# A change to a kernel

A Trainium2 kernel in raw Bass. Each change is traced through the code before it is run; then its result is given, and at the end why.

## The inputs

The reference program's inputs, by name, type and shape:

~~~text
L0_attn_x: float32 [8, 512, 128]
L0_attn_time_maa_x: float32 [1, 1, 128]
L0_attn_time_maa: float32 [4, 1, 1, 128]
L0_attn_time_maa_w1: float32 [128, 128]
L0_attn_time_maa_w2: float32 [4, 128, 32]
L0_attn_time_decay: float32 [1, 1, 128]
L0_attn_time_decay_w1: float32 [64, 128]
L0_attn_time_decay_w2: float32 [128, 64]
L0_attn_time_aaaaa: float32 [1, 1, 128]
L0_attn_time_aaa_w1: float32 [16, 128]
L0_attn_time_aaa_w2: float32 [128, 16]
L0_attn_time_kkk_w1: float32 [16, 128]
L0_attn_time_kkk_w2: float32 [128, 16]
L0_attn_gate_w1: float32 [128, 128]
L0_attn_gate_w2: float32 [128, 128]
L0_attn_time_misc_a: float32 [1, 1, 128]
L0_attn_ma_w1: float32 [16, 128]
L0_attn_ma_w2: float32 [128, 16]
L0_attn_time_misc_k: float32 [1, 1, 128]
L0_attn_mk_w1: float32 [16, 128]
L0_attn_mk_w2: float32 [128, 16]
L0_attn_receptance: float32 [128, 128]
L0_attn_key_w: float32 [128, 128]
L0_attn_value: float32 [128, 128]
L0_attn_output: float32 [128, 128]
L0_attn_ln_w: float32 [128]
L0_attn_ln_b: float32 [128]
L0_attn_time_faaaa: float32 [128]
L0_ffn_Wr: float32 [48, 128]
L0_ffn_W1: float32 [48, 4, 128, 128]
L0_ffn_b1: float32 [48, 4, 128]
L0_ffn_W2: float32 [48, 4, 128, 32]
L0_ffn_b2: float32 [48, 4, 32]
L1_attn_Wq: float32 [256, 128]
L1_attn_Wk: float32 [256, 128]
L1_attn_Wv: float32 [128, 128]
L1_attn_Wo: float32 [128, 128]
L1_ffn_Wg: float32 [128, 8]
L1_ffn_W1: float32 [8, 128, 512]
L1_ffn_b1: float32 [8, 512]
L1_ffn_W2: float32 [8, 512, 128]
L1_ffn_b2: float32 [8, 128]
L2_attn_qkv_w: float32 [128, 384]
L2_attn_qkv_b: float32 [384]
L2_attn_out_w: float32 [128, 128]
L2_attn_out_b: float32 [128]
L2_attn_g_attn: float32 [128]
L2_attn_b_attn: float32 [128]
L2_attn_g1: float32 [128]
L2_attn_b1: float32 [128]
L2_attn_g2: float32 [128]
L2_attn_b2: float32 [128]
L2_attn_w_ctx: float32 [128, 128]
L2_attn_w_x: float32 [128, 128]
L2_attn_b_inl: float32 [128]
L2_attn_ff_w1: float32 [128, 512]
L2_attn_ff_b1: float32 [512]
L2_attn_ff_w2: float32 [512, 128]
L2_attn_ff_b2: float32 [128]
L2_ffn_w1_w: float32 [512, 128]
L2_ffn_w1_s: float32 [512]
L2_ffn_w2_w: float32 [512, 128]
L2_ffn_w2_s: float32 [512]
L2_ffn_h1_w: float32 [512, 512]
L2_ffn_h1_s: float32 [512]
L2_ffn_h2_w: float32 [512, 512]
L2_ffn_h2_s: float32 [512]
L2_ffn_w3_w: float32 [128, 512]
L2_ffn_w3_s: float32 [128]
L3_attn_W_in: float32 [128, 812]
L3_attn_W_out: float32 [256, 128]
L3_attn_dt_bias: float32 [4]
L3_attn_B_bias: float32 [4, 128]
L3_attn_C_bias: float32 [4, 128]
L3_attn_B_norm_w: float32 [128]
L3_attn_C_norm_w: float32 [128]
L3_attn_D: float32 [4]
L3_ffn_Wq: float32 [128, 128]
L3_ffn_Wk: float32 [128, 128]
L3_ffn_Wv: float32 [128, 128]
L3_ffn_Wo: float32 [128, 128]
L3_ffn_Wff: float32 [128, 128]
~~~

## The kernel

This version passes the check below. Parts that the changes do not touch are left out, as marked.

~~~python
from contextlib import ExitStack
import numpy as np
import concourse.bass as bass
from concourse import mybir
F32 = mybir.dt.float32
BF16 = mybir.dt.bfloat16
U32 = mybir.dt.uint32
I32 = mybir.dt.int32
ALU = mybir.AluOpType
ACT = mybir.ActivationFunctionType
AX = mybir.AxisListType
B, T, C = 8, 512, 128
NT = B * T
NB = T // 128
# ... lines 15 to 17 left out
def sems(nc, ctx, tag, names, lanes=1):
    made = {n: [nc.alloc_semaphore(f"{tag}_{n}{a}") for a in range(lanes)] for n in names.split()}
    ctx.callback(clear, nc, [s for lane in made.values() for s in lane])
    return made if lanes > 1 else {n: s[0] for n, s in made.items()}
# ... lines 22 to 24 left out
def norm_phase(nc, K, layer, src="X", dst="XN", gain=None, shift=None):
    X, XN, cst = K[src], K[dst], K["cst"]
    L = 4
    with ExitStack() as ctx:
        S = sems(nc, ctx, f"n{layer}", "mean cent sq var std rstd gained xn", L)
        ps = ctx.enter_context(nc.psum_tensor(f"n{layer}_ps", [128, 2 * L, T], F32))
# ... lines 31 to 67 left out
        def _(act):
            with act.Fori(0, B // L) as i:
# ... lines 70 to 78 left out
                for a in range(L):
                    act.wait_ge(S["std"][a], i + 1)
                    act.activation(sq[:, a, :], sq[:, a, :], ACT.Exp, scale=-0.5).then_inc(S["rstd"][a], 1)
def rwkv_pre_phase(nc, K):
    XN, cst, W, Qd = K["XN"], K["cst"], K["w0"], K["Qd"]
    KK, EW, BB, KV, VV, RR, BON, GG = range(8)
    with ExitStack() as ctx:
        S = sems(nc, ctx, "rp", "diff xxx mixps mix delta xf lowps lowr low hips hev kksq z "
                 "lateps a ma mk nrm az ez lz w ew wm km f1 f2 k2 kn rn kkn b vps v k3 rk bonps q stored", LANES)
        ps = ctx.enter_context(nc.psum_tensor("rp_ps", [128, LANES, 4, T], F32))
        sb = lambda name, n: ctx.enter_context(nc.sbuf_tensor("rp_" + name, [128, LANES, n, T], F32))
# ... lines 90 to 222 left out
        def _(act):
            with act.Fori(0, IT) as i:
# ... lines 225 to 245 left out
                for a in range(LANES):
# ... lines 247 to 249 left out
                    act.activation(t[:, a, 1, :], t[:, a, 1, :], ACT.Exp, scale=-1.0).then_inc(S["ez"][a], 1)
                    act.wait_ge(S["nrm"][a], i + 1)
                    act.activation(xf[:, a, 1, :], xf[:, a, 1, :], ACT.Exp, scale=-0.5).then_inc(S["rn"][a], 1)
# ... lines 253 to 268 left out
def scan_and_experts_phase(nc, K):
    cst, Xt, Acc, IDX, WGT = K["cst"], K["Xt"], K["Acc"], K["IDX"], K["WGT"]
    w1d, w2d, b1d, b2d = K["A"]["e_w1"], K["A"]["e_w2"], K["A"]["e_b1"], K["A"]["e_b2"]
    Qd, Yd = K["Qd"], K["Yd"]
    H, N = 16, 8
# ... lines 274 to 277 left out
    EL = E // IT
    EG = EL // LANES
    with ExitStack() as ctx:
        S = sems(nc, ctx, "rs", "loaded vk steps yprod y stored", LANES)
        zeroed = sems(nc, ctx, "rs", "zeroed")["zeroed"]
        F = [sems(nc, ctx, f"rsf{n}", "folded", LANES)["folded"] for n in range(2)]
# ... lines 284 to 296 left out
        before = ctx.enter_context(nc.sbuf_tensor("rs_before", [128, N, N], F32))
        outer = ctx.enter_context(nc.sbuf_tensor("rs_outer", [128, N, N], F32))
        X = sems(nc, ctx, "ex", "w xg idx fetched tps xgt hps h yps y added", EL)
        biases = sems(nc, ctx, "exb", "biases")["biases"]
        tps = ctx.enter_context(nc.psum_tensor("ex_tps", [128, 2, T], F32))
        hps = ctx.enter_context(nc.psum_tensor("ex_hps", [128, EG, S4, CAP], F32))
        yps = ctx.enter_context(nc.psum_tensor("ex_yps", [128, 2, 512], F32))
# ... lines 304 to 331 left out
        def _(g):
# ... lines 333 to 355 left out
            def outputs(i, a):
# ... lines 357 to 365 left out
                for half, step in ((4, 0), (2, 1), (1, 2)):
                    out = yt if half == 1 else yp[:, :, :, 0:half]
                    if step:
                        g.wait_ge(F[step - 1][a], i + 1)
                    if half == 1:
                        out = yt.unsqueeze(3)
                    g.tensor_tensor(out, yp[:, :, :, 0:half], yp[:, :, :, half:2 * half],
                                    ALU.add).then_inc(S["y"][a] if half == 1 else F[step][a], 1)
            def fetch(i, a):
                for e in range(a * EG, (a + 1) * EG):
                    g.wait_ge(X["added"][e], 16 * i)
                    g.nop(nofuse=True)
                    g.tensor_copy(idx[:, e:e + 1], IDX[:, bass.ds(i * EL + e, 1)]).then_inc(X["idx"][e], 1)
                for e in range(a * EG, (a + 1) * EG):
                    g.wait_ge(X["tps"][e], i)
                    g.wait_ge(X["idx"][e], i + 1)
                    g.nop(nofuse=True)
# ... lines 383 to 385 left out
            def add(i, e):
# ... lines 387 to 391 left out
                g.nop(nofuse=True)
# ... lines 393 to 448 left out
        def _(v):
# ... lines 450 to 454 left out
            with v.Fori(0, IT) as i:
                for a in range(LANES):
# ... lines 457 to 461 left out
                    for t in range(CH):
# ... lines 463 to 473 left out
                        v.tensor_reduce(r[:], prod[:, 0], AX.X, ALU.add).then_inc(chain, 1)
# ... lines 475 to 490 left out
                    v.nop().then_inc(S["steps"][a], 1)
        @block.scalar
        def _(act):
            act.wait_ge(biases, 16)
            with act.Fori(0, IT) as i:
                for a in range(LANES):
# ... lines 497 to 511 left out
                    for e in group:
                        act.wait_ge(X["yps"][e], i + 1)
                        act.wait_ge(X["added"][e], 16 * i)
                        act.activation(ye[:, e, :], yps[:, e % 2, 0:C], ACT.Copy,
                                       scale=WGT[:, bass.ds(i * EL + e, 1)]).then_inc(X["y"][e], 1)
# ... lines 517 to 520 left out
def rwkv_out_phase(nc, K):
    SX, cst, W, Qd, Yd = K["SX"], K["cst"], K["w0"], K["Qd"], K["Yd"]
# ... lines 523 to 525 left out
    with ExitStack() as ctx:
        S = sems(nc, ctx, "ro", "loaded mean cent sq var std rstd yn ynb yb o sps s", L)
        ps = ctx.enter_context(nc.psum_tensor("ro_ps", [128, L, 2, T], F32))
# ... lines 529 to 556 left out
        def _(act):
            with act.Fori(0, IT) as i:
# ... lines 559 to 565 left out
                for a in range(L):
                    act.wait_ge(S["std"][a], i + 1)
                    act.activation(sq[:, a, :], sq[:, a, :], ACT.Exp, scale=-0.5).then_inc(S["rstd"][a], 1)
# ... lines 569 to 586 left out
def route_phase(nc, K):
    XN, cst, W, Xt, Acc, LOG = K["XN"], K["cst"], K["w0"], K["Xt"], K["Acc"], K["LOG"]
    IT = B // 2
    Xv = Xt.rearrange("(b j p) c -> b p j c", p=128, j=NB)
    with ExitStack() as ctx:
        S = sems(nc, ctx, "rt", "xs logps logit tps tok stored", 2)
        P = sems(nc, ctx, "rtp", "zero zeroed blank")
        lps = ctx.enter_context(nc.psum_tensor("rt_lps", [128, 2, T], F32))
        tps = ctx.enter_context(nc.psum_tensor("rt_tps", [128, 2, NB, C], F32))
# ... lines 596 to 644 left out
def best_eight(v, K, P, r):
    LOG, best, at, top, where = K["LOG"], K["BEST"], K["AT"], K["TOP"], K["WHERE"]
# ... lines 647 to 649 left out
    v.nop(nofuse=True)
    v.max(top[:], LOG[:]).then_inc(P["best"], 1)
    v.wait_ge(P["best"], r + 1)
    v.nop(nofuse=True)
    v.max_index(where[:], top[:], LOG[:]).then_inc(P["at"], 1)
    v.wait_ge(P["at"], r + 1)
    v.nop(nofuse=True)
    v.match_replace(LOG[:], top[:], LOG[:], -3.0e38).then_inc(P["taken"], 1)
    v.tensor_copy(best[:, eight], top[:])
    v.tensor_copy(at[:, eight], where[:]).then_inc(P["kept"], 1)
def choice_phase(nc, K):
    cst, IDX, WGT, best, at = K["cst"], K["IDX"], K["WGT"], K["BEST"], K["AT"]
    H = K["LOG"].shape[0]
    half = lambda a: slice(64 * a, 64 * a + E)
    with ExitStack() as ctx:
        P = sems(nc, ctx, "ch", "atf turned side flipped at2 val first diff gated rows neg e rsum w cols idx")
        tps = ctx.enter_context(nc.psum_tensor("ch_tps", [128, 2, H], F32))
        fps = ctx.enter_context(nc.psum_tensor("ch_fps", [128, 2, E], F32))
        rps = ctx.enter_context(nc.psum_tensor("ch_rps", [E, CAP], F32))
        wps = ctx.enter_context(nc.psum_tensor("ch_wps", [128, E], F32))
# ... lines 670 to 672 left out
        first = ctx.enter_context(nc.sbuf_tensor("ch_first", [128, E], F32))
# ... lines 674 to 692 left out
        def _(act):
            act.wait_ge(P["neg"], 1)
            act.activation(w[:], rps[:], ACT.Exp, bias=small[:, 0:1], accum_out=small[:, 1:2]).then_inc(P["e"], 1)
        @block.vector
        def _(v):
# ... lines 698 to 712 left out
            v.tensor_reduce(small[:, 0:1], rps[:], AX.X, ALU.max, negate=True).then_inc(P["neg"], 1)
# ... lines 714 to 719 left out
def collect_phase(nc, K):
    GX, cst, Acc = K["GX"], K["cst"], K["Acc"]
    Av = Acc.rearrange("(b j p) c -> b p j c", p=128, j=NB)
    with ExitStack() as ctx:
        S = sems(nc, ctx, "co", "loaded tps g", LANES)
        tps = ctx.enter_context(nc.psum_tensor("co_tps", [128, LANES, T], F32))
# ... lines 726 to 750 left out
def choose_phase(nc, K):
    XN, cst, W, Sd, Gd = K["XN"], K["cst"], K["w1"], K["Sd"], K["Gd"]
    IT = B // LANES
    PER = 128 // E1
    with ExitStack() as ctx:
        S = sems(nc, ctx, "ch", "logps score", LANES)
        P = sems(nc, ctx, "chp", "out back thr0 cand count total keep thr gt need eqn off rank ok sel gate stored")
        lps = ctx.enter_context(nc.psum_tensor("ch_lps", [128, LANES, T], F32))
        tot = ctx.enter_context(nc.psum_tensor("ch_tot", [128, 1], F32))
        rows = ctx.enter_context(nc.sbuf_tensor("ch_rows", [E1, NT], F32))
        sc = ctx.enter_context(nc.sbuf_tensor("ch_sc", [128, NT // PER], F32))
# ... lines 762 to 764 left out
        cnt = ctx.enter_context(nc.sbuf_tensor("ch_cnt", [128, 1], F32))
# ... lines 766 to 799 left out
        def _(v):
# ... lines 801 to 803 left out
            for n in range(BITS):
# ... lines 805 to 809 left out
                v.tensor_scalar(m[:, 0, :], sc[:], cand[:, 0:1], None, ALU.is_ge, ALU.add,
                                accum_out=cnt[:]).then_inc(P["count"], 1)
# ... lines 812 to 816 left out
            v.tensor_scalar(m[:, 0, :], sc[:], thr[:, 0:1], None, ALU.is_gt, ALU.add,
                            accum_out=cnt[:]).then_inc(P["count"], 1)
            v.wait_ge(P["total"], BITS + 1)
            v.tensor_scalar(need[:], tot[:], -1.0, float(CAP1), ALU.mult, ALU.add).then_inc(P["need"], 1)
            v.tensor_scalar(m[:, 1, :], sc[:], thr[:, 0:1], None, ALU.is_equal, ALU.add,
                            accum_out=cnt[:]).then_inc(P["eqn"], 1)
# ... lines 823 to 835 left out
def ffn1_phase(nc, K):
    XN, GX, W, Gd = K["XN"], K["GX"], K["w1"], K["Gd"]
    F = 4
    with ExitStack() as ctx:
        S = sems(nc, ctx, "f1", "gates used x")
        H = sems(nc, ctx, "f1h", "ps act yps t", E1)
        w1 = ctx.enter_context(nc.sbuf_tensor("f1_w1s", [128, E1, F * 128], F32))
        w2 = ctx.enter_context(nc.sbuf_tensor("f1_w2s", [128, E1, F, C], F32))
        hps = ctx.enter_context(nc.psum_tensor("f1_hps", [128, F, T], F32))
        yps = ctx.enter_context(nc.psum_tensor("f1_yps", [128, 2, T], F32))
# ... lines 846 to 861 left out
        def _(pe):
            pe.wait_ge(loaded, 32)
            def down(i, e):
# ... lines 865 to 873 left out
            with pe.Fori(0, B) as i:
                for e in range(E1):
# ... lines 876 to 880 left out
                        pe.matmul(hps[:, f, :], w1[:, e, f * 128:(f + 1) * 128], XN[:, bass.ds(i * T, T)],
                                  start=True, stop=True).then_inc(HB[f]["ps"][e], 1)
                    if e:
                        down(i, e - 1)
                down(i, E1 - 1)
        @block.scalar
        def _(act):
            with act.Fori(0, B) as i:
                for e in range(E1):
                    if e >= 2:
                        act.wait_ge(H["yps"][e - 2], i + 1)
                    else:
                        act.wait_ge(H["yps"][e + E1 - 2], i)
                    for f in range(F):
                        act.wait_ge(HB[f]["ps"][e], i + 1)
                        act.activation(h[:, e % 2, f, :], hps[:, f, :], ACT.Gelu,
                                       bias=W("ffb1")[:, e * F + f:e * F + f + 1]).then_inc(HB[f]["act"][e], 1)
        @block.vector
        def _(v):
            with v.Fori(0, B) as i:
                v.wait_ge(S["gates"], 16 * E1 * (i + 1))
                for e in range(E1):
                    out = GX[:, bass.ds(i * T, T)] if e == 0 else t[:]
                    v.wait_ge(H["yps"][e], i + 1)
                    v.scalar_tensor_tensor(out=out, in0=yps[:, e % 2, :], scalar=W("ffb2")[:, e:e + 1],
                                           in1=g[:, e, :], op0=ALU.add, op1=ALU.mult).then_inc(H["t"][e], 1)
                    v.wait_ge(H["t"][e], i + 1)
                    if e:
                        v.tensor_tensor(GX[:, bass.ds(i * T, T)], GX[:, bass.ds(i * T, T)], t[:],
# ... lines 910 to 916 stand in the diff
    L = 4
    IT = B // L
    with ExitStack() as ctx:
        S = sems(nc, ctx, "in", "x2 v0 mean cent sq var std rstd gained n "
                 "x3 mean2 cent2 sq2 var2 std2 rstd2 gained2 n2 out", L)
        small = sems(nc, ctx, "inw", "w")["w"]
        R = sems(nc, ctx, "inr", "pre u t v xs", L)
        HF = sems(nc, ctx, "inf", "ps h used", L)
        ps = ctx.enter_context(nc.psum_tensor("in_ps", [128, L, 2, T], F32))
        sb = lambda name, *n: ctx.enter_context(nc.sbuf_tensor("in_" + name, [128, L, *n, T], F32))
        x2, xs, vel, tmp, u, h = sb("x2"), sb("xs"), sb("vel"), sb("tmp"), sb("u"), sb("h", 2)
        step_x = ctx.enter_context(nc.sbuf_tensor("in_step_x", [128, 128], F32))
        block = ctx.enter_context(nc.Block())
        def row(i, a):
            return bass.ds((i * L + a) * T, T)
        @block.tensor
        def _(pe):
            with pe.Fori(0, IT) as i:
                for a in range(L):
                    pe.wait_ge(S["x2"][a], i + 1)
                    pe.wait_ge(S["out"][a], i)
                    pe.matmul(ps[:, a, 0, :], cst("mean"), x2[:, a, :], start=True, stop=True).then_inc(S["mean"][a], 1)
                for a in range(L):
                    pe.wait_ge(S["sq"][a], i + 1)
                    pe.matmul(ps[:, a, 1, :], cst("mean"), u[:, a, :], start=True, stop=True).then_inc(S["var"][a], 1)
                for k in range(ITERS):
                    for a in range(L):
                        if k:
                            pe.wait_ge(R["u"][a], i * ITERS + k)
# ... lines 946 to 976 left out
        def _(act):
            with act.Fori(0, IT) as i:
# ... lines 979 to 984 left out
                for a in range(L):
                    act.wait_ge(S["std"][a], i + 1)
                    act.activation(tmp[:, a, :], tmp[:, a, :], ACT.Exp, scale=-0.5).then_inc(S["rstd"][a], 1)
# ... lines 988 to 998 left out
                for a in range(L):
                    act.wait_ge(S["std2"][a], i + 1)
                    act.activation(tmp[:, a, :], tmp[:, a, :], ACT.Exp, scale=-0.5).then_inc(S["rstd2"][a], 1)
# ... lines 1002 to 1059 left out
def split_phase(nc, K, tag, src, wq, wk, wv, tiles, dim, bias=None, qscale=1.0):
    X, VA, Pd = K[src], K["VA"], K["Pd"]
    H = 16
    D = VA.shape[-1] - 1
    N = 2 * tiles
    with ExitStack() as ctx:
        S = sems(nc, ctx, tag, "xs vps v ones")
        U = [sems(nc, ctx, f"{tag}{a}", "ps f hi r1 mid lo stored", N) for a in range(1)][0]
        ps = ctx.enter_context(nc.psum_tensor(tag + "_ps", [128, N, T], F32))
        vps = ctx.enter_context(nc.psum_tensor(tag + "_vps", [128, NB, C], F32))
# ... lines 1070 to 1075 left out
        def _(pe):
            with pe.Fori(0, B) as i:
                for n in range(N):
                    pe.wait_ge(U["f"][n], i)
                    w = (wq if n < tiles else wk)[:, (n % tiles) * 128:(n % tiles + 1) * 128]
                    pe.matmul(ps[:, n, :], w, X[:, bass.ds(i * T, T)], start=True, stop=True).then_inc(U["ps"][n], 1)
# ... lines 1082 to 1087 left out
        def _(act):
            with act.Fori(0, B) as i:
                for n in range(N):
                    act.wait_ge(U["ps"][n], i + 1)
                    act.wait_ge(U["r1"][n], i)
                    act.activation(f[:, n, :], ps[:, n, :], ACT.Identity, scale=qscale if n < tiles else 1.0,
                                   bias=0.0 if bias is None else bias[:, n:n + 1]).then_inc(U["f"][n], 1)
                    act.wait_ge(U["f"][n], i + 1)
                    act.wait_ge(U["stored"][n], 16 * i)
                    act.activation(p[:, n, 0, :], f[:, n, :], ACT.Copy).then_inc(U["hi"][n], 1)
                for n in range(N):
                    act.wait_ge(U["r1"][n], i + 1)
                    act.activation(p[:, n, 1, :], r[:, n, :], ACT.Copy).then_inc(U["mid"][n], 1)
        @block.vector
        def _(v):
            v.memset(VA[:], 1.0).then_inc(S["ones"], 1)
            v.wait_ge(S["ones"], 1)
            with v.Fori(0, B) as i:
                v.wait_ge(S["vps"], i)
                v.tensor_copy(xs[:], X[:, bass.ds(i * T, T)]).then_inc(S["xs"], 1)
                for n in range(N):
                    v.wait_ge(U["hi"][n], i + 1)
                    v.wait_ge(U["lo"][n], i)
                    v.tensor_tensor(r[:, n, :], f[:, n, :], p[:, n, 0, :], ALU.subtract).then_inc(U["r1"][n], 1)
                v.wait_ge(S["vps"], i + 1)
                out = VA[:, bass.ds(i * NB, NB), :, 0:D]
# ... lines 1114 to 1116 left out
                else:
                    v.tensor_tensor(out, got, K["w2"]("v_b_row").rearrange("p (h d) -> p h d", h=H).unsqueeze(
                        1).to_broadcast([128, NB, H, D]), ALU.add).then_inc(S["v"], 1)
                for n in range(N):
                    v.wait_ge(U["mid"][n], i + 1)
                    v.tensor_tensor(p[:, n, 2, :], r[:, n, :], p[:, n, 1, :], ALU.subtract).then_inc(U["lo"][n], 1)
        @block.sync
        def _(sp):
            with sp.Fori(0, B) as i:
                for n in range(N):
                    sp.wait_ge(U["lo"][n], i + 1)
                    sp.dma_start(Pd[i, n // tiles, :, (n % tiles) * 128:(n % tiles + 1) * 128].rearrange("c r t -> r c t"),
                                 p[:, n]).then_inc(U["stored"][n], 16)
            for n in range(N):
                sp.wait_ge(U["stored"][n], 16 * B)
def load_stacks(sp, Pd, row, first, n, qs, ks, loaded, D):
    for at, (pq, pk) in enumerate(TERMS):
        for side, part, dst in ((0, pq, qs), (1, pk, ks)):
            src = Pd[row, side, part, first * D:(first + n) * D]
            sp.dma_start(dst[at * D:(at + 1) * D], src.rearrange("(h d) t -> d h t", d=D)).then_inc(loaded, 16)
GROUPS, GH = 4, 4
def open_bank(pe, K, bank):
    pe.matmul(bank, K["zero"][:, 0:128], K["zero"][:], start=True, stop=False, skip_group_check=True)
def causal_phase(nc, K, tag, dst, D, softmax):
    VA, Pd, cst, out = K["VA"], K["Pd"], K["cst"], K[dst]
    H, DV = GROUPS * GH, 8
    BUF = 4
    R = len(TERMS) * D + (2 if softmax else 0)
    LOADS = 16 * (2 * len(TERMS) + (1 if softmax else 0))
    SC = (float(1 / np.sqrt(D)),) if softmax else (0.25 * 0.5 ** 0.5,)
    with ExitStack() as ctx:
        S = sems(nc, ctx, tag, "ones ready count half vc sums vsum den rec num y")
        G = sems(nc, ctx, tag + "g", "loaded out va num_placed den_placed", GROUPS)
        HD = sems(nc, ctx, tag + "h", "score power masked av", H)
        ps = ctx.enter_context(nc.psum_tensor(tag + "_ps", [128, 2, 3 * T], F32))
        O = ctx.enter_context(nc.psum_tensor(tag + "_o", [128, 2, T], F32))
        qs = ctx.enter_context(nc.sbuf_tensor(tag + "_qs", [R, GROUPS, GH, T], BF16))
        ks = ctx.enter_context(nc.sbuf_tensor(tag + "_ks", [R, GROUPS, GH, T], BF16))
        va = ctx.enter_context(nc.sbuf_tensor(tag + "_va", [128, NB, H, 2 * DV], F32))
        vc = ctx.enter_context(nc.sbuf_tensor(tag + "_vc", [128, NB, H, DV], F32))
        pw = ctx.enter_context(nc.sbuf_tensor(tag + "_pw", [128, BUF, 3, T], F32))
        osb = ctx.enter_context(nc.sbuf_tensor(tag + "_osb", [128, GROUPS, T], F32))
        row = lambda name: ctx.enter_context(nc.sbuf_tensor(tag + "_" + name, [128, T], F32))
# ... lines 1160 to 1164 left out
        def _(sp):
            if softmax:
                sp.wait_ge(S["ones"], 1)
            def load(i, g):
                sp.wait_ge(HD["score"][GH * g + GH - 1], i)
                load_stacks(sp, Pd, i, g * GH, GH, qs[:, g], ks[:, g], G["loaded"][g], D)
                if softmax:
                    sp.dma_start(qs[R - 2:R, g], K["Md"][i, :, g * GH:(g + 1) * GH]).then_inc(G["loaded"][g], 16)
            def place(i, g):
                sp.wait_ge(S["y"], i)
                sp.nop(nofuse=True)
                sp.wait_ge(G["out"][g], i + 1)
                sp.nop(nofuse=True)
                for a in range(GH):
                    h = g * GH + a
                    sp.dma_start(num[h * DV:(h + 1) * DV, :],
                                 osb[32 * a:32 * a + DV, g, :]).then_inc(G["num_placed"][g], 16)
            for g in range(GROUPS):
                load(0, g)
            with sp.Fori(1, B) as i:
                for g in range(GROUPS):
                    load(i, g)
                    place(i - 1, g)
            for g in range(GROUPS):
                place(B - 1, g)
        @block.tensor
        def _(pe):
            def scores(i, h):
                g = h // GH
                if h % GH == 0:
                    pe.wait_ge(G["loaded"][g], LOADS * (i + 1))
# ... lines 1196 to 1199 left out
                for jk in range(NB):
                    at, n = KEYS_AT[jk], T - 128 * jk
                    k, q = ks[:, g, h % GH, jk * 128:(jk + 1) * 128], qs[:, g, h % GH, jk * 128:T]
                    if softmax:
                        pe.matmul(ps[:, h % 2, at:at + 128], K["cb"]("identb"), K["cb"]("neg_across"),
# ... lines 1205 to 1211 left out
            def values(i, h0):
                g = h0 // GH
                if h0 % GH == 0:
                    if g >= 2:
                        pe.wait_ge(G["out"][g - 2], i + 1)
# ... lines 1217 to 1219 left out
                    else:
                        pe.wait_ge(G["out"][g + 2], i)
                    open_bank(pe, K, O[:, g % 2, :])
                pe.wait_ge(G["va"][g], i + 1)
# ... lines 1224 to 1233 left out
            def sums(i):
                pe.wait_ge(S["vc"], i + 1)
                pe.wait_ge(G["out"][GROUPS - 2], i + 1)
# ... lines 1237 to 1240 left out
                last.then_inc(S["sums"], 1)
            def turn(i, last):
                for h in range(0, H, 2):
# ... lines 1244 to 1248 left out
                    if h == H - 2 and not softmax:
                        sums(i)
# ... lines 1251 to 1259 left out
        def _(act):
            with act.Fori(0, B) as i:
                for h in range(H):
# ... lines 1263 to 1267 left out
                    act.activation(pw[:, h % BUF].rearrange("p g x -> p (g x)")[:, 0:SPAN], ps[:, h % 2, 0:SPAN],
                                   ACT.Exp if softmax else ACT.Square, scale=SC[0],
                                   bias=0.0 if softmax else cst("rhalf")).then_inc(HD["power"][h], 1)
        @block.gpsimd
        def _(gp):
            def fetch(i, g):
                gp.wait_ge(HD["av"][GH * g + GH - 1], i)
                gp.nop(nofuse=True)
                gp.tensor_copy(va[:, :, g * GH:(g + 1) * GH, 0:DV],
                               VA[:, bass.ds(i * NB, NB), g * GH:(g + 1) * GH, 0:DV]).then_inc(G["va"][g], 1)
            def place(i, g):
                gp.wait_ge(G["out"][g], i + 1)
                gp.wait_ge(S["y"], i)
                gp.nop(nofuse=True)
                for a in range(GH):
                    h = g * GH + a
                    gp.dma_start(den[h * DV:(h + 1) * DV, :],
                                 osb[32 * a + DV:32 * a + 2 * DV, g, :]).then_inc(G["den_placed"][g], 16)
            def turn(i, first):
                for g in range(GROUPS):
# ... lines 1288 to 1290 left out
                if not softmax:
                    gp.wait_ge(S["sums"], i)
                    gp.nop(nofuse=True)
# ... lines 1294 to 1299 left out
            for g in range(GROUPS):
                place(B - 1, g)
        @block.vector
        def _(v):
            if softmax:
                v.memset(ks[:], 1.0).then_inc(S["ones"], 1)
# ... lines 1306 to 1309 left out
            def evacuate(i, g):
                v.wait_ge(HD["av"][GH * g + GH - 1], i + 1)
                v.wait_ge(G["num_placed"][g], 16 * GH * i)
                v.wait_ge(G["den_placed"][g], 16 * GH * i)
                v.tensor_copy(osb[:, g, :], O[:, g % 2, :]).then_inc(G["out"][g], 1)
            def finish(i):
                for g in range(GROUPS):
                    v.wait_ge(G["num_placed"][g], 16 * GH * (i + 1))
                    v.wait_ge(G["den_placed"][g], 16 * GH * (i + 1))
# ... lines 1319 to 1329 left out
            def turn(i, first):
                for h in range(H):
                    if not softmax:
                        v.wait_ge(HD["power"][h], i + 1)
                        v.tensor_tensor(pw[:, h % BUF, :, 0:128], pw[:, h % BUF, :, 0:128],
                                        cst("tri").unsqueeze(1).to_broadcast([128, 3, 128]), ALU.mult)
                        v.tensor_tensor(pw[:, h % BUF, 1, 384:512], pw[:, h % BUF, 1, 384:512], cst("tri"),
                                        ALU.mult).then_inc(HD["masked"][h], 1)
                    if h % GH == 1 and h > GH:
                        evacuate(i, h // GH - 1)
                    if h == GH + 2 and not first:
                        finish(i - 1)
                if not softmax:
                    v.wait_ge(S["sums"], i + 1)
                    v.tensor_copy(vsum[:], O[:, 0, :]).then_inc(S["vsum"], 1)
                evacuate(i, GROUPS - 1)
                if not softmax:
                    v.wait_ge(S["vsum"], i + 1)
            turn(0, True)
            with v.Fori(1, B) as i:
                turn(i, False)
            finish(B - 1)
def maxima_and_mlp_phase(nc, K):
    XN, GX, W = K["XN"], K["GX"], K["w2f"]
    F = 4
    STEPS = F + 4 * F + 2
    Pd, Md, cst, cb = K["Pd"], K["Md"], K["cst"], K["cb"]
    H, D = GROUPS * GH, 8
    R = len(TERMS) * D
    LOADS = 16 * 2 * len(TERMS)
# ... lines 1360 to 1369 stand in the diff
        h2 = ctx.enter_context(nc.sbuf_tensor("gm_h2", [128, F, T], F32))
        tps = ctx.enter_context(nc.psum_tensor("mx_tps", [H, T], F32))
        qs = ctx.enter_context(nc.sbuf_tensor("mx_qs", [R, GROUPS, GH, T], BF16))
        ks = ctx.enter_context(nc.sbuf_tensor("mx_ks", [R, GROUPS, GH, T], BF16))
        mx = ctx.enter_context(nc.sbuf_tensor("mx_mx", [128, NB, H], F32))
        parts = ctx.enter_context(nc.sbuf_tensor("mx_parts", [H, 2, T], BF16))
# ... lines 1376 to 1384 stand in the diff
            def layers(i, step):
                if step < F:
                    f = step
                    x = XN[:, bass.ds(i * T, T)]
                    for n in range(2):
                        bank = 2 * f % F + n
                        if f >= 2:
                            pe.wait_ge(L[n]["sb"][f - 2], i + 1)
                        else:
                            pe.wait_ge(M["out"] if bank == 0 else L[3]["sb"][bank], i)
                        pe.matmul(mps[:, bank, :], W(("w1", "w2")[n])[:, f * 128:(f + 1) * 128], x,
                                  start=True, stop=True).then_inc(L[n]["ps"][f], 1)
                    return
                n, f, half = 2 + (step - F) // (2 * F), (step - F) // 2 % F, step % 2
                if n < 4:
                    src, ready = ((h0, L[1]["sb"]), (h1, L[2]["sb"]))[n - 2]
                    if half == 0:
                        pe.wait_ge(L[f % 2]["sb"][2 + f // 2] if n == 2 else L[2]["sb"][f], i + 1)
                    for j in (2 * half, 2 * half + 1):
                        pe.wait_ge(ready[j], i + 1)
                        last = pe.matmul(mps[:, f, :], W(("h1", "h2")[n - 2])[:, j * 512 + f * 128:j * 512 + (f + 1) * 128],
                                         src[:, j, :], start=(j == 0), stop=(j == F - 1))
                    if half:
                        last.then_inc(L[n]["ps"][f], 1)
                else:
                    for j in (2 * half, 2 * half + 1):
                        pe.wait_ge(L[3]["sb"][j], i + 1)
                        last = pe.matmul(mps[:, 0, :], W("w3")[:, j * C:(j + 1) * C], h2[:, j, :],
                                         start=(j == 0), stop=(j == F - 1))
                    if half:
                        last.then_inc(M["ops"], 1)
            with pe.Fori(0, B) as i:
                for h in range(H):
# ... lines 1418 to 1457 stand in the diff
                        v.wait_ge(L[0]["sb"][f], i + 1)
                        v.wait_ge(L[2]["ps"][F - 1], i)
                        v.scalar_tensor_tensor(out=h0[:, f, :], in0=mps[:, 2 * f % F + 1, :], scalar=W("s2")[:, f:f + 1],
                                               in1=h1[:, f, :], op0=ALU.mult, op1=ALU.mult).then_inc(L[1]["sb"][f], 1)
                v.wait_ge(S["tps"], i + 1)
                v.wait_ge(S["stored"], 16 * i)
                v.tensor_copy(parts[:, 0, :], tps[:]).then_inc(S["hi"], 1)
                v.wait_ge(S["hi"], i + 1)
                v.tensor_tensor(parts[:, 1, :], tps[:], parts[:, 0, :], ALU.subtract).then_inc(S["mid"], 1)
                v.wait_ge(M["ops"], i + 1)
                v.tensor_scalar(GX[:, bass.ds(i * T, T)], mps[:, 0, :], W("s3"), None, ALU.mult).then_inc(M["out"], 1)
        @block.scalar
        def _(act):
            with act.Fori(0, B) as i:
                for f in range(F):
                    act.wait_ge(L[0]["ps"][f], i + 1)
                    act.wait_ge(L[3]["ps"][F - 1], i)
                    act.activation(h1[:, f, :], mps[:, 2 * f % F, :], ACT.Silu,
                                   scale=W("s1")[:, f:f + 1]).then_inc(L[0]["sb"][f], 1)
                for n, dst, sc in ((2, h1, "sh1"), (3, h2, "sh2")):
                    for f in range(F):
                        act.wait_ge(L[n]["ps"][f], i + 1)
                        if n == 3:
                            act.wait_ge(M["ops"], i)
                        act.activation(dst[:, f, :], mps[:, f, :], ACT.Gelu,
                                       scale=W(sc)[:, f:f + 1]).then_inc(L[n]["sb"][f], 1)
                act.wait_ge(S["mid"], i + 1)
                act.dma_start(Md[i].rearrange("n h t -> h n t"), parts[:]).then_inc(S["stored"], 16)
            act.wait_ge(S["stored"], 16 * B)
def project_phase(nc, K, tag, name, w, bias=0.0):
    X = K[name]
    L = 4
    with ExitStack() as ctx:
        S = sems(nc, ctx, tag, "ps out", L)
        ps = ctx.enter_context(nc.psum_tensor(tag + "_ps", [128, L, T], F32))
# ... lines 1493 to 1507 left out
def column_attention_phase(nc, K):
    GX, VA, Pd, cst = K["GX"], K["VA"], K["Pd"], K["cst"]
    H, D = GROUPS * GH, 8
    R = len(TERMS) * D
# ... lines 1512 to 1514 left out
    with ExitStack() as ctx:
        G = sems(nc, ctx, "cag", "loaded out placed", GROUPS)
        U = sems(nc, ctx, "cau", "score top exp", NB)
        V = sems(nc, ctx, "cav", "value", BUF * NB)
        HD = sems(nc, ctx, "cah", "rz vz", H)
        ps = ctx.enter_context(nc.psum_tensor("ca_ps", [128, NB, T], F32))
        O = ctx.enter_context(nc.psum_tensor("ca_o", [128, 2, T], F32))
        qs = ctx.enter_context(nc.sbuf_tensor("ca_qs", [R, 2, GH, T], BF16))
        ks = ctx.enter_context(nc.sbuf_tensor("ca_ks", [R, 2, GH, T], BF16))
        pw = ctx.enter_context(nc.sbuf_tensor("ca_pw", [128, BUF, NB, T], F32))
        mx = ctx.enter_context(nc.sbuf_tensor("ca_mx", [128, H, NB], F32))
        z = ctx.enter_context(nc.sbuf_tensor("ca_z", [128, H, NB], F32))
        vs = ctx.enter_context(nc.sbuf_tensor("ca_vs", [128, BUF, NB, D], F32))
        osb = ctx.enter_context(nc.sbuf_tensor("ca_osb", [128, GROUPS, T], F32))
        block = ctx.enter_context(nc.Block())
        @block.sync
        def _(sp):
            def turn(i, first):
                for g in range(GROUPS):
                    if g >= 2 or not first:
                        sp.wait_ge(U["score"][NB - 1], i * H + GH * (g - 1))
                    load_stacks(sp, Pd, i, g * GH, GH, qs[:, g % 2], ks[:, g % 2], G["loaded"][g], D)
# ... lines 1537 to 1540 left out
        def _(gp):
            with gp.Fori(0, B) as i:
                for g in range(GROUPS):
                    gp.wait_ge(G["out"][g], i + 1)
                    for a in range(GH):
                        h = g * GH + a
                        gp.dma_start(GX[h * D:(h + 1) * D, bass.ds(i * T, T)],
                                     osb[32 * a:32 * a + D, g, :]).then_inc(G["placed"][g], 16)
            for g in range(GROUPS):
                gp.wait_ge(G["placed"][g], 16 * GH * B)
        @block.tensor
        def _(pe):
            def score(i, h, jk):
                if h % GH == 0 and jk == 0:
                    pe.wait_ge(G["loaded"][h // GH], LOADS * (i + 1))
                pe.wait_ge(U["exp"][jk], i * H + h)
                pe.matmul(ps[:, jk, :], ks[:, h // GH % 2, h % GH, jk * 128:(jk + 1) * 128],
                          qs[:, h // GH % 2, h % GH, :], start=True, stop=True).then_inc(U["score"][jk], 1)
            def value(i, h, jk):
                g = h // GH
                if jk == 0:
                    if h % GH == 0:
                        if g >= 2:
                            pe.wait_ge(G["out"][g - 2], i + 1)
                        else:
                            pe.wait_ge(G["out"][g + 2], i)
# ... lines 1567 to 1569 left out
                pe.matmul(O[32 * (h % GH):32 * (h % GH) + D, g % 2, :], vs[:, h % BUF, jk, :],
# ... lines 1571 to 1590 left out
        def _(act):
            with act.Fori(0, B) as i:
                for h in range(H):
                    for jk in range(NB):
                        act.wait_ge(V["value"][h % BUF * NB + jk], i * (H // BUF) + h // BUF)
                        act.wait_ge(U["top"][jk], i * H + h + 1)
                        act.activation(pw[:, h % BUF, jk, :], ps[:, jk, :], ACT.Exp,
                                       bias=mx[:, h, jk:jk + 1], accum_out=z[:, h, jk:jk + 1]).then_inc(U["exp"][jk], 1)
        @block.vector
        def _(v):
            def weigh(i, h):
                v.wait_ge(U["exp"][NB - 1], i * H + h + 1)
# ... lines 1603 to 1605 left out
                v.tensor_tensor(vs[:, h % BUF], VA[:, bass.ds(i * NB, NB), h, 0:D],
                                z[:, h, :].unsqueeze(2).to_broadcast([128, NB, D]), ALU.mult).then_inc(HD["vz"][h], 1)
            def evacuate(i, g):
                h = GH * g + GH - 1
                v.wait_ge(V["value"][h % BUF * NB + NB - 1], i * (H // BUF) + h // BUF + 1)
                v.wait_ge(G["placed"][g], 16 * GH * i)
                v.tensor_copy(osb[:, g, :], O[:, g % 2, :]).then_inc(G["out"][g], 1)
            def turn(i, first):
                for h in range(H):
                    for jk in range(NB):
                        v.wait_ge(U["score"][jk], i * H + h + 1)
                        v.tensor_reduce(mx[:, h, jk:jk + 1], ps[:, jk, :], AX.X,
                                        ALU.max, negate=True).then_inc(U["top"][jk], 1)
# ... lines 1619 to 1621 left out
                    if (h - AHEAD) % GH == 0 and (h > AHEAD or not first):
                        evacuate(i if g >= 0 else i - 1, g % GROUPS)
# ... lines 1624 to 1627 left out
            evacuate(B - 1, GROUPS - 2)
            evacuate(B - 1, GROUPS - 1)
def l2_gelu_phase(nc, K):
    GX, cst, W = K["GX"], K["cst"], K["w3"]
    L = 4
    IT = B // L
    with ExitStack() as ctx:
        S = sems(nc, ctx, "lg", "z z1 sq ss std rs n w w1 sq2 ss2 std2 rs2 n2 out", L)
        ps = ctx.enter_context(nc.psum_tensor("lg_ps", [128, L, 2, T], F32))
# ... lines 1637 to 1660 left out
        def _(act):
            with act.Fori(0, IT) as i:
                for tag, src in (("", "z1"), ("2", "w1")):
# ... lines 1664 to 1670 left out
                    for a in range(L):
                        act.wait_ge(S["std" + tag][a], i + 1)
                        act.activation(sq[:, a, :], sq[:, a, :], ACT.Exp, scale=-0.5).then_inc(S["rs" + tag][a], 1)
# ... lines 1674 to 1688 left out
def ssm_rows_phase(nc, K):
    XN, cst, W, Rd, COL = K["XN"], K["cst"], K["w3a"], K["Rd"], K["COL"]
    HB = B * 4
    with ExitStack() as ctx:
        S = sems(nc, ctx, "sr", "ps z az ez lz sp a1 adt ell sub gam bd beta cps col stored sp2")
        ps = ctx.enter_context(nc.psum_tensor("sr_ps", [HB, 3, T], F32))
        cps = ctx.enter_context(nc.psum_tensor("sr_cps", [128, 3, NB, HB], F32))
# ... lines 1696 to 1714 left out
        def _(act):
# ... lines 1716 to 1720 left out
            act.activation(e[:], e[:], ACT.Exp, scale=-1.0).then_inc(S["ez"], 1)
# ... lines 1722 to 1754 left out
def ssm_phase(nc, K):
    XN, SX, cst, W, Rd, COL = K["XN"], K["SX"], K["cst"], K["w3a"], K["Rd"], K["COL"]
    H = 4
# ... lines 1758 to 1760 left out
    with ExitStack() as ctx:
        S = sems(nc, ctx, "ss", "xs dx rows bcps ang angsb pj2 xt sq ms std rs norm at th n n1 c1 c2 clamp "
                 "sin abs cos cosm yz sps s z0 z0sb z1 z1sb")
        HD = sems(nc, ctx, "sh", "cps b0 t2 turned qk dd dec m1 m2 dm a y", H)
        ps = ctx.enter_context(nc.psum_tensor("ss_ps", [128, 8, T], F32))
        sb = lambda name, *n: ctx.enter_context(nc.sbuf_tensor("ss_" + name, [128, *n], F32))
# ... lines 1767 to 1866 left out
        def _(act):
# ... lines 1868 to 1873 left out
            def turn(i, first):
# ... lines 1875 to 1885 left out
                act.activation(sq[:], sq[:], ACT.Exp, scale=-0.5).then_inc(S["rs"], 1)
# ... lines 1887 to 1890 left out
                act.activation(th[:, 1, :], th[:, 1, :], ACT.Sin, scale=-1.0, bias=cst("halfpi")).then_inc(S["cos"], 1)
# ... lines 1892 to 1958 left out
                v.tensor_tensor(ang[:], ang[:], dtb[:], ALU.mult).then_inc(S["at"], 1)
# ... lines 1960 to 2031 left out
def rows_at(places, n):
    out = np.zeros((n, places[0][1].shape[1]), np.float32)
    for at, a in places:
# ... lines 2035 to 2079 left out
    return {
        "w1": L("w1_w").T, "w2": L("w2_w").T, "h1": wide(L("h1_w")), "h2": wide(L("h2_w")), "w3": wide(L("w3_w")),
        "s1": cols(L("w1_s")), "s2": cols(L("w2_s")), "sh1": cols(L("h1_s")), "sh2": cols(L("h2_s")),
        "s3": col(L("w3_s")),
    }
def w3f_parts(I):
    L = lambda n: I["L3_ffn_" + n]
    return {"q": L("Wq"), "k": L("Wk"), "v": L("Wv"), "wo": L("Wo"), "wff": L("Wff")}
def w3a_parts(I):
    L = lambda n: I["L3_attn_" + n]
    w = L("W_in")
    o = np.cumsum([0, 256, 256, 128, 128, 4, 4, 4, 32])
    z, x, bb, cc, dt, aa, trap, ang = [w[:, o[n]:o[n + 1]] for n in range(8)]
    rows = np.zeros((C, 3, B, B, 4), np.float32)
    for n, part in enumerate((dt, aa, trap)):
        for b in range(B):
            rows[:, n, b, b] = part
    def turned(a):
        return np.concatenate([a[..., 32:64], a[..., 0:32], np.zeros_like(a[..., 64:])], -1)
    return {
        "in": np.concatenate([z, x, bb, cc, ang, ang, ang, ang], 1), "rows": rows.reshape(C, -1),
        "out": L("W_out").reshape(2, 128, C).transpose(1, 0, 2).reshape(128, 2 * C),
        "dt_bias": col(np.broadcast_to(L("dt_bias"), (B, 4))), "bc_w": np.stack([L("B_norm_w"), L("C_norm_w")], 1),
        "bc_b": np.concatenate([L("B_bias"), L("C_bias")]).T,
        "bc_rb": turned(np.concatenate([L("B_bias"), L("C_bias")])).T,
        "bc_rw": turned(np.stack([L("B_norm_w"), L("C_norm_w")])).T,
        "in_turned": np.concatenate([turned(bb), turned(cc)], 1),
        "d_row": np.broadcast_to(np.repeat(L("D"), 64), (128, 256)),
    }
def constb_parts():
# ... lines 2110 to 2116 stand in the diff
    out = np.zeros((128, GROUPS, 128), np.float32)
    for g in range(GROUPS):
        for h in range(GH):
            for d in range(8):
                out[32 * h + first + (d if n > 1 else 0), g, 8 * (g * GH + h) + d] = 1
    return out.reshape(128, GROUPS * 128)
def const_parts():
    i = np.arange(128)
    return {
        "ident": np.eye(128, dtype=np.float32),
        "mean": np.full((128, 128), 1 / C, np.float32),
        "ones": np.ones((128, 128), np.float32),
        "headsum": (i[:, None] // 8 == i[None] // 8).astype(np.float32),
        "tri": (i[:, None] <= i[None]).astype(np.float32),
        "headmean": (i[:, None] // 8 == i[None] // 8).astype(np.float32) / 8,
        "exsum": (i[:, None] // 16 == i[None] // 16).astype(np.float32),
        "exbefore": ((i[:, None] // 16 == i[None] // 16) & (i[:, None] < i[None])).astype(np.float32),
        "onerow": np.ones((128, 512), np.float32),
        "stri": (i[:, None] < i[None]).astype(np.float32),
        "rot": ((i[:, None] < 64) & (i[None] < 64) & (i[:, None] == (i[None] + 32) % 64)).astype(np.float32),
        "spread": np.concatenate([((i[:, None] // 32 == h) & (i[None] < 64) & (i[:, None] % 32 == i[None] % 32))
                                  .astype(np.float32) for h in range(4)], 1),
        "spread_sin": np.concatenate([((i[:, None] // 32 == h) & (i[None] < 64) & (i[:, None] % 32 == i[None] % 32))
                                      * np.where(i[None] < 32, -1, 1).astype(np.float32) for h in range(4)], 1),
        "halfpi": np.full((128, 1), np.pi / 2, np.float32),
        "halfwide": np.concatenate([0.5 * (i[:, None] <= i[None]), np.full((128, T - 128), 0.5)], 1
# ... lines 2143 to 2148 stand in the diff
        "gn_eps": np.full((128, 1), 0.00064, np.float32),
        "mhalf": np.full((128, 1), -0.5, np.float32),
        "tiny": np.full((128, 1), 1e-24, np.float32),
    }
def pack(parts):
    at, place, cols = 0, {}, []
    for n, a in parts.items():
        full = np.zeros((128, a.shape[1]), np.float32)
        full[:a.shape[0]] = a
        place[n] = (at, a.shape[0], a.shape[1])
        at += a.shape[1]
        cols.append(full)
    return np.concatenate(cols, 1), place
def view(tile, place):
    def get(name):
        at, rows, n = place[name]
        return tile[0:rows, at:at + n]
    return get
def update_phase(nc, K, layer, out=None):
    X, SX, GX = K["X"], K["SX"], K["GX"]
    PARTS = 4
    N = NT // PARTS
    with ExitStack() as ctx:
        S = sems(nc, ctx, f"u{layer}", "gate prod added stored", 1)
        block = ctx.enter_context(nc.Block())
        @block.scalar
        def _(act):
            for n in range(PARTS):
                p = slice(n * N, (n + 1) * N)
                act.activation(GX[:, p], GX[:, p], ACT.Silu).then_inc(S["gate"], 1)
# ... lines 2179 to 2213 left out
def network(nc, A, out, places):
    with ExitStack() as ctx:
# ... lines 2216 to 2225 left out
        def tile(scope, name, shape, dtype, layer=""):
# ... lines 2227 to 2253 left out
        with ExitStack() as layer:
# ... lines 2255 to 2257 left out
            K["Pd"] = K["Pd1"]
# ... lines 2259 to 2267 left out
        with ExitStack() as layer:
# ... lines 2269 to 2271 left out
            K["cb"] = view(K["cb_tile"], places["cb_f32"][0])
# ... lines 2273 to 2276 left out
            at = {p: K["cb"](p) for p in places["cb_f32"][0]}
# ... lines 2278 to 2280 left out
            scratch("Pd", [B, 2, 3, C, T], BF16)
# ... lines 2282 to 2308 left out
    I = {n: _np.asarray(a) for n, a in inputs.items()}
# ... lines 2310 to 2328 left out
~~~

## The check

Each version is built for the chip and then run in the instruction-level simulator with its race detector on. The run must end, and the outputs must be finite and agree with the reference within bounds. A version can fail by a data race, a semaphore race, a deadlock, NaN or inf, wrong values, a read of memory that it has not written, or a refusal by the build. The simulator fills memory that was never written with NaN and refuses most reads of bytes that still belong to an earlier tile.

## Change 1, to the kernel above

~~~diff
--- before.py
+++ after.py
@@ -910,7 +910,7 @@
                                         ALU.add).then_inc(H["act"][e], 1)
                         v.wait_ge(H["act"][e], i + 1)
                 v.nop().then_inc(S["x"], 1)
-QUERIES_AT = {3: 0, 2: T, 0: T + 384, 1: 2 * T}
+UNITS = (((3, 0),), ((2, 0),), ((1, 0), (0, 256)))
 def inertia_phase(nc, K):
     XN, SX, cst, W = K["XN"], K["SX"], K["cst"], K["w2"]
     ITERS, F = 8, 4
@@ -1360,10 +1360,11 @@
     with ExitStack() as ctx:
         S = sems(nc, ctx, "mx", "tps hi mid stored")
         G = sems(nc, ctx, "mxg", "loaded", GROUPS)["loaded"]
-        HD = sems(nc, ctx, "mxh", "far top", H)
+        U = sems(nc, ctx, "mxu", "far top", 3)
         M = sems(nc, ctx, "gm", "ops out")
         L = [sems(nc, ctx, f"gm{n}", "ps sb", F) for n in range(4)]
-        ps = ctx.enter_context(nc.psum_tensor("mx_ps", [128, 3 * T], F32))
+        ps = ctx.enter_context(nc.psum_tensor("mx_ps", [128, 3, T], F32))
+        sums = ctx.enter_context(nc.sbuf_tensor("mx_sums", [128, 3, T], F32))
         mps = ctx.enter_context(nc.psum_tensor("gm_ps", [128, F, T], F32))
         h0 = ctx.enter_context(nc.sbuf_tensor("gm_h0", [128, F, T], F32))
         h1 = ctx.enter_context(nc.sbuf_tensor("gm_h1", [128, F, T], F32))
@@ -1376,9 +1377,11 @@
         block = ctx.enter_context(nc.Block())
         @block.sync
         def _(sp):
-            with sp.Fori(0, B) as i:
+            for g in range(GROUPS):
+                load_stacks(sp, Pd, 0, g * GH, GH, qs[:, g], ks[:, g], G[g], D)
+            with sp.Fori(1, B) as i:
                 for g in range(GROUPS):
-                    sp.wait_ge(HD["far"][GH * g + GH - 1], i)
+                    sp.wait_ge(U["far"][2], i * H + GH * (g + 1) - H)
                     load_stacks(sp, Pd, i, g * GH, GH, qs[:, g], ks[:, g], G[g], D)
         @block.tensor
         def _(pe):
@@ -1418,40 +1421,35 @@
                     g = h // GH
                     if h % GH == 0:
                         pe.wait_ge(G[g], LOADS * (i + 1))
-                    if h:
-                        pe.wait_ge(HD["top"][h - 1], i + 1)
-                    else:
-                        pe.wait_ge(HD["top"][H - 1], i)
-                    for jq in range(NB):
-                        at, n = QUERIES_AT[jq], 128 * (jq + 1)
-                        q, k = qs[:, g, h % GH, jq * 128:(jq + 1) * 128], ks[:, g, h % GH, :]
-                        if jq:
-                            pe.matmul(ps[:, at:at + n - 128], q, k[:, 0:n - 128], start=True, stop=True)
-                        pe.matmul(ps[:, at + n - 128:at + n], cb("identb"), cb("neg_down"),
-                                  start=True, stop=False)
-                        last = pe.matmul(ps[:, at + n - 128:at + n], q, k[:, n - 128:n],
-                                         start=False, stop=True)
-                    last.then_inc(HD["far"][h], 1)
-                    layers(i, h)
-                layers(i, H)
-                pe.wait_ge(HD["top"][H - 1], i + 1)
+                    for u, tiles in enumerate(UNITS):
+                        pe.wait_ge(U["top"][u], i * H + h)
+                        for jq, at in tiles:
+                            n = 128 * (jq + 1)
+                            last = pe.matmul(ps[:, u, at:at + n], qs[:, g, h % GH, jq * 128:(jq + 1) * 128],
+                                             ks[:, g, h % GH, 0:n], start=True, stop=True)
+                        last.then_inc(U["far"][u], 1)
+                    for step in range(STEPS * h // H, STEPS * (h + 1) // H):
+                        layers(i, step)
+                for u in range(len(UNITS)):
+                    pe.wait_ge(U["top"][u], i * H + H)
                 pe.wait_ge(S["mid"], i)
                 for j in range(NB):
                     last = pe.transpose(tps[:, j * 128:(j + 1) * 128], mx[:, j, :], cst("ident"))
                 last.then_inc(S["tps"], 1)
-                for step in range(H + 1, STEPS):
-                    layers(i, step)
         @block.vector
         def _(v):
             with v.Fori(0, B) as i:
                 v.wait_ge(S["tps"], i)
                 for h in range(H):
-                    v.wait_ge(HD["far"][h], i + 1)
-                    for jq in range(NB):
-                        at = QUERIES_AT[jq]
-                        last = v.tensor_reduce(mx[:, jq, h:h + 1], ps[:, at:at + 128 * (jq + 1)], AX.X,
-                                               ALU.max, negate=True)
-                    last.then_inc(HD["top"][h], 1)
+                    for u, tiles in enumerate(UNITS):
+                        v.wait_ge(U["far"][u], i * H + h + 1)
+                        v.nop(nofuse=True)
+                        for jq, at in tiles:
+                            n = 128 * (jq + 1)
+                            last = v.tensor_tensor_reduce(out=sums[:, u, at:at + n], in0=ps[:, u, at:at + n],
+                                                          in1=cst("down")[:, T - n:T], scale=-1.0, scalar=3.0e38,
+                                                          op0=ALU.add, op1=ALU.min, accum_out=mx[:, jq, h:h + 1])
+                        last.then_inc(U["top"][u], 1)
                     if h < F:
                         f = h
                         v.wait_ge(L[1]["ps"][f], i + 1)
@@ -2110,7 +2108,6 @@
     i = np.arange(128)
     return {
         "identb": np.eye(128, dtype=np.float32),
-        "neg_down": np.where(i[None] > i[:, None], -1e30, 0).astype(np.float32),
         "neg_across": np.where(i[:, None] > i[None], -1e30, 0).astype(np.float32),
     }
 def closing(first, n):
@@ -2143,6 +2140,7 @@
                                    ).astype(np.float32),
         "halfcount": 0.5 * np.arange(1, T + 1, dtype=np.float32)[None],
         "close": closing(0, 8), "close_den": closing(8, 1),
+        "down": np.where(np.arange(T)[None] - 384 > i[:, None], -1e30, 0).astype(np.float32),
         "flip": np.eye(128, dtype=np.float32)[::-1],
         "rhalf": np.full((128, 1), 0.5 ** 0.5, np.float32),
         "eps": np.full((128, 1), 1e-5, np.float32),
~~~

### Trace

1. Hunks in order.
   - `QUERIES_AT` is dropped and `UNITS` added, at module level.
   - Semaphores `HD` (far, top × 16) become `U` (far, top × 3). `mx_ps` is reshaped from `[128, 3 * T]` to `[128, 3, T]`. SBUF `mx_sums [128, 3, T]` F32 is new.
   - Sync: the first load of each group leaves the loop, and later loads wait on `U["far"][2]`.
   - Tensor: one matmul per query tile and no mask matmul. The `layers` steps are respread, all of them before the transposes.
   - Vector: `tensor_reduce` becomes `tensor_tensor_reduce` with `cst("down")`, writing `sums` and `mx`.
   - `neg_down` leaves the bf16 constants and `down` joins the fp32 ones.

2. Tables. `UNITS` gives unit 0: jq 3, columns 0:512; unit 1: jq 2, columns 0:384; unit 2: jq 1 at 0:256 and jq 0 at 256:384. Each unit is one 2 KiB bank of `ps`. Banks: 3 for `ps`, 4 for `mps`, 1 for `tps`, which makes 8, as before. Unit 2 has two matmuls with `start=True` in one bank. Does the second spoil the first? The Trainium skill's page "PSUM — Partial Sum Buffer" states that the first-matmul flag clears bits and not data; jq 0 writes 256:384, disjoint from 0:256, and neither result is accumulated onto later. Both results stand.

3. Mask. `down` column x is -1e30 where x - 384 > p. The slice `[:, T - n:T]` makes x = 512 - n + c.
   - jq 3, n = 512: x = c, masked where c - 384 > p, the diagonal block 384:512.
   - jq 0, n = 128: x = 384 + c, masked where c > p.
   - jq 1, n = 256: x = 256 + c, masked where c - 128 > p.

   These are keys after the query, as the old `neg_down` (`i[None] > i[:, None]`) on the last 128 columns. `pack` places `down` as 128 rows by 512 columns, and `view` returns it whole, so the slice is in bounds. Its bytes arrive with the rest of the packed constants; the loading lines are left out, but the passing `cst("ident")` comes from the same tile.

4. Value. By the operand names, `sums` holds (ps + down) × -1 and `accum_out` the minimum of that started at 3.0e38. The minimum of negated scores is minus the maximum, which is what `negate=True` stored in `mx`. A masked element is about +1e30, below 3.0e38, finite in fp32, and above any live score's negation. Every query keeps at least its own key. The Trainium skill does not give this instruction's formula, so the order of scale and reduction rests on the names.

5. Operands. `in0` is PSUM, `in1` and `out` SBUF, all fp32 and 128 partitions, with the same n columns. One tensor input is in PSUM, within the limit of one. `mx[:, jq, h:h + 1]` is a `[128, 1]` accumulator. Nothing here is narrow or misaligned. `sums` costs 3 × 512 × 4 = 6 KiB a partition and `down` 2 KiB. The total cannot be formed because tiles are left out. In this phase qs and ks take 32 KiB, h0 to h2 24, parts 2, sums 6, which is moderate. `down` also grows the constants elsewhere, and that total too is unseen.

6. PSUM handshake. PE waits `U["top"][u] >= i*H + h`; vector waits `U["far"][u] >= i*H + h + 1`. At i=0, h=0: 0, the matmul runs, far=1, the reduce runs, top=1. At h=1 PE needs 1. At i=1, h=0 PE needs 16, and sixteen heads gave 16. Last: i=7, h=15 needs 127, and vector needs 128. Each unit bumps once a head, so no count is off. PE rewrites a bank only after vector's read of that bank, and vector reads only after PE's last matmul in it. Can the `far` increment on the jq 0 matmul fire before jq 1 is done? The skill's page "TensorE: Matmul & The Clock Gate" has matmuls start and complete in program order; no.

7. `sums` is rewritten every head with no direct self-wait. Is that write-after-write ordered? The chain is top[u] after the previous head, PE's wait on it, far[u], vector's wait. Inside unit 2 the two instructions write 0:256 and 256:384 of `sums` and different `mx` columns. Nothing reads `sums`. Closed.

8. `mx`. Transposes wait for all three `U["top"][u] >= i*H + H`, so 16 heads of every unit. Vector's next writes come after `v.wait_ge(S["tps"], i)`. `tps` is rewritten after `pe.wait_ge(S["mid"], i)`, and `mid` follows vector's read of it. Ordered both ways.

9. Loads. At i=1, g=0 sync waits 16 + 4 - 16 = 4: heads 0 to 3 of row 0. At g=3: 16, heads 12 to 15. At i=7, g=3: 112. `far[2]` is the last unit of a head, so units 0 and 1 have also read their stacks. `G[g]` for row i is full before PE starts group g, so two rows' DMAs never share the count. The first loads used to wait for 0, so nothing is lost.

10. Could moving `layers` lock PE against vector? STEPS = 22. The ranges give step 0 at h=0, 1 at h=1, 2 and 3 at h=2, 4 at h=3, 5 at h=4, 6 and 7 at h=5, and at h=15 steps 20 and 21.
    - Vector at h=0 waits `L[1]["ps"][0]`, from step 0, issued after head 0's units. Fine.
    - Steps 2 and 3 need `L[n]["sb"][0]` and `[1]`; vector gives `L[1]["sb"][1]` at h=1, needing far for h=1 and step 1, both earlier on PE.
    - Step 5 needs `L[1]["sb"][3]`, from vector at h=3, needing `L[1]["ps"][3]` from step 3 at h=2, earlier.
    - Steps 12 to 21 need scalar's Gelu outputs, which scalar makes before its `S["mid"]` wait.
    - Vector's tail waits `S["tps"]` then `M["ops"]`; PE issues ops first and transposes after, and neither needs the tail of the same row.
    - Row i step 0 waits `M["out"] >= i`, given by vector's tail of row i-1 once PE has finished that row.

    No cycle.

11. Dropped names. `HD`, `QUERIES_AT` and `neg_down` have no printed use left; `causal_phase` uses `KEYS_AT` and `neg_across`, and its `identb` stays. Uses in left-out lines cannot be settled. Six semaphores replace 32.

12. Weighing. No race, cycle or wrong index was found. The riskiest new access is the `tensor_tensor_reduce` read of `ps[:, u]` against PE's rewrite, closed by `pe.wait_ge(U["top"][u], i * H + h)`. What remains is the space taken by `down` and `sums` and the builder's treatment of the new instruction. The forecast is a pass.

Verdict before the run: it passes the check (chance of passing: 84 in 100).

### Result

The version passed the check. It also gave the right result on a Trainium2 chip.

## Why change 1 passed

A near version failed with a data race:

~~~text
RaceCondition: Single-core race (core 0)
WRITE(mx_sums) without proper synchronization with prior op WRITE(mx_sums) which is DVE instruction #4762, but this WRITE is only synchronized with DVE instructions through #4761.
Prior Instruction I-7151 : DVE TENSOR_TENSOR_REDUCE_ADD_MIN out=[dt.float32@mx_sums_set:[[512, 128], [1, 512]], dt.float32@mx_mx_set+48:[[64, 128], [1, 1]]] in=[dt.float32@mx_ps_set:[[1536, 128], [1, 512]], dt.float32@w_cst_set+4865:[[5510, 128], [1, 512]], 300000000000000000000000000000000000000, -1] isa_opcode=174 verify=True op_name=TENSOR_TENSOR_REDUCE_ADD_MIN rd1_en=True subdim=0 shape=CustomDveShape.TTSS imm2=0.0 row=1 perf_max=0 stateful=False 
[cut]
~~~

From that version to this one:

~~~diff
--- before.py
+++ after.py
@@ -1365,5 +1365,5 @@
         L = [sems(nc, ctx, f"gm{n}", "ps sb", F) for n in range(4)]
         ps = ctx.enter_context(nc.psum_tensor("mx_ps", [128, 3, T], F32))
-        sums = ctx.enter_context(nc.sbuf_tensor("mx_sums", [128, T], F32))
+        sums = ctx.enter_context(nc.sbuf_tensor("mx_sums", [128, 3, T], F32))
         mps = ctx.enter_context(nc.psum_tensor("gm_ps", [128, F, T], F32))
         h0 = ctx.enter_context(nc.sbuf_tensor("gm_h0", [128, F, T], F32))
@@ -1447,5 +1447,5 @@
                         for jq, at in tiles:
                             n = 128 * (jq + 1)
-                            last = v.tensor_tensor_reduce(out=sums[:, 0:n], in0=ps[:, u, at:at + n],
+                            last = v.tensor_tensor_reduce(out=sums[:, u, at:at + n], in0=ps[:, u, at:at + n],
                                                           in1=cst("down")[:, T - n:T], scale=-1.0, scalar=3.0e38,
                                                           op0=ALU.add, op1=ALU.min, accum_out=mx[:, jq, h:h + 1])
~~~

The easiest break was the scratch output of `tensor_tensor_reduce`. Nothing reads `sums`, yet its writes still need ordering.

Before a unit's instruction, vector waits only on that unit's `U["far"][u]`. That says nothing about the reduce just issued for another unit. The passing version allocates `mx_sums` as `[128, 3, T]` and writes `sums[:, u, at:at + n]`. Units therefore never overlap, and in unit 2 columns 0:256 and 256:384 are disjoint. The same bytes return one head later, behind `.then_inc(U["top"][u], 1)`, PE's `pe.wait_ge(U["top"][u], i * H + h)`, the `far` increment and vector's wait.

The near version had `[128, T]` and `sums[:, 0:n]`, so all four reduces of a head started at column 0. The message names a WRITE(mx_sums) against a prior DVE WRITE, #4762, with synchronization only through #4761. The prior instruction, I-7151, is 512 wide and accumulates at `mx_mx_set+48`: jq 3, head 0, unit 0. The later write is cut off; it is likely unit 1's, over 0:384. In unit 2 the near version also put jq 1 and jq 0 over common columns with no wait between them.

The deciding rule, that overlapping writes on the vector engine (DVE) need proper synchronization between them, comes from the message.

The trace in hindsight. The forecast was right. Step 7 decided it: it asked about write-after-write on `sums` and closed it with the `top`, PE, `far` chain and the disjoint columns. It did not say that jq 1's own write carries no increment: `top[2]` rises on jq 0, the instruction after it, and the run accepted that.

Step 11 is false in saying of `HD` "have no printed use left": `causal_phase` and `column_attention_phase` print their own `HD`; only this phase's is gone. The other numbers recount correctly.

Step 12 ranks the PSUM read as riskiest; the near run points to `sums`.

Steps 3 and 5 rested partly on left-out lines, and step 4 on operand names. The pass settles the space and the constant's loading. For the instruction's formula it shows only that the outputs agree within bounds.

To carry over. When a reduction is replaced by an instruction that also writes a full elementwise output, check that each write to that scratch either has its own bytes or has a semaphore path or an explicit drain between it and the last write there, even if nothing reads it.
